# A change to a kernel

A Trainium2 kernel in Tile for eight cores. Each change is traced through the code before it is run; then its result is given, and at the end why.

## The inputs

From the reference program:

~~~python
kernel_name = 'mk_flamingo_gated_d2_seqx_r8_c36bc8'
~~~

The reference program's inputs, by name, type and shape, before any split over the cores:

~~~text
x: bfloat16 [8, 56, 128]
ctx_1024: bfloat16 [8, 1500, 128]
g_xattn: bfloat16 [2]
g_ffn: bfloat16 [2]
L0_xattn_Wq: bfloat16 [128, 128]
L0_xattn_bq: bfloat16 [128]
L0_xattn_Wk: bfloat16 [128, 128]
L0_xattn_bk: bfloat16 [128]
L0_xattn_Wv: bfloat16 [128, 128]
L0_xattn_bv: bfloat16 [128]
L0_xattn_Wo: bfloat16 [128, 128]
L0_xattn_bo: bfloat16 [128]
L0_ffn_Wr: bfloat16 [128, 8]
L0_ffn_W1: bfloat16 [8, 128, 512]
L0_ffn_b1: bfloat16 [8, 512]
L0_ffn_W2: bfloat16 [8, 512, 128]
L0_ffn_b2: bfloat16 [8, 128]
L1_xattn_Wk: bfloat16 [128, 128]
L1_xattn_Wv: bfloat16 [128, 128]
L1_xattn_bv: bfloat16 [128]
L1_xattn_Wq: bfloat16 [128, 128]
L1_xattn_bq: bfloat16 [128]
L1_xattn_Wo: bfloat16 [128, 128]
L1_xattn_bo: bfloat16 [128]
L1_ffn_w1: bfloat16 [512, 128]
L1_ffn_conv_w: bfloat16 [512, 1, 3]
L1_ffn_conv_b: bfloat16 [512]
L1_ffn_w2: bfloat16 [128, 512]
~~~

## The kernel

This version passes the check below. Lines that stand in the diff are not repeated here, as marked.

~~~python
import numpy as np
import ml_dtypes
import concourse.bass as bass
import concourse.tile as tile
from concourse import mybir
F32 = mybir.dt.float32
BF = mybir.dt.bfloat16
F16 = mybir.dt.float16
ALU = mybir.AluOpType
ACT = mybir.ActivationFunctionType
AX = mybir.AxisListType
S = 56
D = 128
H = 16
E = 8
NT = 12
KT = 125
NK = 1500
EPS = 1e-5
MAGIC = 12582912.0
LNEXP = "natural_log_exp_and_others"
def input_shard_spec():
    b = ("core_a", "core_b", "hbm")
    return {"x": (b, None, None), "ctx_1024": (b, None, None)}
def kernel(tc, ins, outs):
    nc = tc.nc
    V, A, G, T = nc.vector, nc.scalar, nc.gpsimd, nc.tensor
    out = outs[0]
    p = np.arange(128)
    cb = np.zeros((128, 128 + 448), np.float32)
    cb[:, 0:128] = np.arange(128)[None, :]
    diag = np.full((128, E, S), 99.0, np.float32)
    for t in range(S):
        diag[t, :, t] = np.arange(E)
    cb[:, 128:] = diag.reshape(128, -1)
    const_b = nc.inline_tensor(cb.astype(ml_dtypes.bfloat16), "const_b")
    with (
        tc.sbuf_pool(name="w", bufs=1) as wp,
# ... lines 39 to 45 stand in the diff
        def st(name, shape, dt=F32):
            return sp.tile(shape, dt, name=name)
        def mps(name, shape, dt=F32):
            return pm.tile(shape, dt, name=name, tag="m")
        sched = tc.manual_schedule()
        sched.__enter__()
        x_sb = W("x_sb", [S, D])
        ctx = W("ctx", [KT, NT, D])
        ctx_d = ins["ctx_1024"][0].rearrange("(p t) d -> p t d", t=NT)
        wq, wk, wv, wo = (W("w" + n, [D, D]) for n in "qkvo")
# ... lines 56 to 118 stand in the diff
            o, n, _ = ro[nm_]
# ... lines 120 to 148 stand in the diff
            A.activation(l[:], src, ACT.Ln, bias=epsc[0:S], scale=scale)
            r = st(name + "_r", [S, 1])
            A.activation(r[:], l[:], ACT.Exp, scale=-0.5)
            return r
        def stats(name, ap):
            b6 = st(name + "_b6", [S, 6])
            V.bn_stats(b6[:], ap)
# ... lines 156 to 214 stand in the diff
            for w in range(2):
                for i in range(4):
                    for j in range(4):
                        lw = (vvX[:, t, :] if w == 0 else onX[:])[:, 136 * i + 32 * j:136 * i + 32 * j + 32]
                        h = 4 * j + i
# ... lines 220 to 255 stand in the diff
        tg = W("tg", [128, 4], F32)
        A.activation(tg[:], tg_ps[:], ACT.Exp, scale=2.0)
# ... lines 258 to 266 stand in the diff
        bc2 = W("bc2", [128, 3])
        V.tensor_copy(bc2[:], bc2_ps[:])
        bvb = W("bvb", [128, 2, S])
        V.tensor_copy(bvb[:], bc2[:, 0:2].unsqueeze(2).to_broadcast([128, 2, S]))
        woX = W("woX", [D, 256])
        V.tensor_copy(woX[:, 0:128], wo[:])
        wst = W("wst", [D, 6], F32)
        V.bn_stats(wst[:], wo[:])
# ... lines 275 to 283 stand in the diff
        xr = W("xr", [S, 2, D], F32)
        V.scalar_tensor_tensor(xr[:, 0, :], c0_ps[:], tg[0:S, 0:1], x_sb[:], ALU.mult, ALU.add)
        xmv = stats("xr", xr[:, 0, :])
        V.tensor_scalar_sub(xr[:, 1, :], xr[:, 0, :], xmv[:, 0:1])
        wrs_ps = mps("wrs_ps", [128, E])
# ... lines 289 to 315 stand in the diff
        V.tensor_scalar(am[:], am_ps[:], 1.0 / 65536.0, 1e-5, ALU.mult, ALU.max)
        ws = W("ws", [128, 2], F32)
        V.reciprocal(ws[:], am[:])
        def ternary(name, src, k):
            a = W(name + "_a", [128, 512])
            b = W(name + "_b", [128, 512])
            V.tensor_scalar(a[:], src, ws[:, k:k + 1], 0.5, ALU.mult, ALU.is_gt)
            V.tensor_scalar(b[:], src, ws[:, k:k + 1], -0.5, ALU.mult, ALU.is_lt)
            t_ = W(name + "_t", [128, 512])
            V.tensor_tensor(t_[:], a[:], b[:], op=ALU.subtract)
            return t_
        t1 = ternary("t1", f1[:].rearrange("p c d -> p (c d)"), 0)
        cwf = W("cwf", [128, 4, 3], F32)
        V.tensor_scalar_mul(cwf[:], cw[:], am[:, 0:1])
        tks = []
        for k in range(3):
            tk = W("tk%d" % k, [128, 4, D])
# ... lines 333 to 572 stand in the diff
        xo = st("xo", [S, D], BF)
        V.scalar_tensor_tensor(xo[:], y2_ps[:], osc[:], x3[:], ALU.mult, ALU.add)
        sched.__exit__(None, None, None)
        every = W("every", [S, 8, D])
        with tc.collective(replica_groups=[list(range(8))], shared_outs=[every[:]], sems=1) as cc:
            (recv,) = cc.sems
            cc.remote_dma_broadcast_einops(every[:], xo[:], remote_sem=recv, repeat="R p f -> S p R f")
            cc.wait_inc(recv, 16, acquire=[every[:]])
        nc.sync.dma_start(out=out.rearrange("b s d -> s b d"), in_=every[:])
~~~

## The check

Each version is built for the chip and then run in the instruction-level simulator with its race detector on. The run must end, and the outputs must be finite and agree with the reference within bounds. A version can fail by a data race, a semaphore race, a deadlock, NaN or inf, wrong values, a read of memory that it has not written, or a refusal by the build. The simulator fills memory that was never written with NaN and refuses most reads of bytes that still belong to an earlier tile. Tile gives a tile its slot at its first write; tiles of one tag take their slots in the order in which the code first writes them, while other ready work may be reordered; a deadlock over slots is found when the kernel is built.

## Change 1, to the kernel above

~~~diff
--- before.py
+++ after.py
@@ -39,7 +39,7 @@
         tc.sbuf_pool(name="s", bufs=1) as sp,
         tc.psum_pool(name="psc", bufs=2) as psc,
         tc.psum_pool(name="pacc", bufs=1) as pacc,
-        tc.psum_pool(name="pm", bufs=2) as pm,
+        tc.psum_pool(name="pm", bufs=3) as pm,
     ):
         def W(name, shape, dt=BF):
             return wp.tile(shape, dt, name=name)
@@ -56,63 +56,42 @@
         cB = W("cB", [128, 576])
         dma = nc.sync.dma_start
         dma(out=x_sb[:], in_=ins["x"][0])
-        dma(out=ctx[:, 0:4, :], in_=ctx_d[:, 0:4, :])
+        dma(out=ctx[:, 0:2, :], in_=ctx_d[:, 0:2, :])
         dma(out=wk[:], in_=ins["L0_xattn_Wk"][:, :])
-        dma(out=ctx[:, 4:8, :], in_=ctx_d[:, 4:8, :])
         dma(out=wq[:], in_=ins["L0_xattn_Wq"][:, :])
-        dma(out=ctx[:, 8:12, :], in_=ctx_d[:, 8:12, :])
+        dma(out=ctx[:, 2:6, :], in_=ctx_d[:, 2:6, :])
         dma(out=wv[:], in_=ins["L0_xattn_Wv"][:, :])
+        dma(out=ctx[:, 6:12, :], in_=ctx_d[:, 6:12, :])
         dma(out=wo[:], in_=ins["L0_xattn_Wo"][:, :])
         wr = W("wr", [D, E])
         dma(out=wr[:], in_=ins["L0_ffn_Wr"][:, :])
         lwk, lwv, lwq, lwo = (W("l" + n, [D, D]) for n in ("wk", "wv", "wq", "wo"))
-        for t_, k_ in ((lwk, "Wk"), (lwq, "Wq"), (lwo, "Wo"), (lwv, "Wv")):
-            dma(out=t_[:], in_=ins["L1_xattn_" + k_][:, :])
-        dma(out=cB[:], in_=const_b[:, :])
         f1 = W("f1", [128, 4, D])
         f2 = W("f2", [D, 512])
         cw = W("cw", [128, 4, 3])
         dma(out=f1[:], in_=ins["L1_ffn_w1"].rearrange("(p c) d -> p c d", c=4))
         dma(out=f2[:], in_=ins["L1_ffn_w2"][:, :])
         dma(out=cw[:], in_=ins["L1_ffn_conv_w"].rearrange("(p c) o k -> p c (o k)", c=4))
-        b1 = W("b1", [128, 512])
-        b2 = W("b2", [128, D])
+        for t_, k_ in ((lwk, "Wk"), (lwq, "Wq"), (lwo, "Wo"), (lwv, "Wv")):
+            dma(out=t_[:], in_=ins["L1_xattn_" + k_][:, :])
+        dma(out=cB[:], in_=const_b[:, :])
         w1 = W("w1", [D, E, 512])
         w2 = W("w2", [128, E, 4, D])
         w1d = ins["L0_ffn_W1"].rearrange("e d f -> d e f")
         w2d = ins["L0_ffn_W2"].rearrange("e (p c) d -> p e c d", c=4)
-        ones_b = W("ones_b", [128, 128])
-        V.memset(ones_b[:], 1.0)
-        epsc = W("epsc", [128, 1], F32)
-        V.memset(epsc[:], EPS)
-        V.memset(b1[:], 0.0)
-        V.memset(b2[:], 0.0)
-        idb_t = W("idb", [128, 128])
-        G.affine_select(out=idb_t[:], in_=ones_b[:], pattern=[[-1, 128]], compare_op=ALU.is_equal,
-                        fill=0.0, base=0, channel_multiplier=1)
-        idb = idb_t[:]
-        rows = W("rows", [1, 6 * 128 + 512 + 4])
+        for i in range(4):
+            dma(out=w1[:, 2 * i:2 * i + 2], in_=w1d[:, 2 * i:2 * i + 2])
+        for i in range(4):
+            dma(out=w2[:, 2 * i:2 * i + 2], in_=w2d[:, 2 * i:2 * i + 2])
+        row_list = [
+            ("bq", "L0_xattn_bq", 128), ("gx", "g_xattn", 2), ("gf", "g_ffn", 2), ("bv", "L0_xattn_bv", 128),
+            ("bo", "L0_xattn_bo", 128), ("bv1", "L1_xattn_bv", 128), ("bq1", "L1_xattn_bq", 128),
+            ("bo1", "L1_xattn_bo", 128), ("cvb", "L1_ffn_conv_b", 512),
+        ]
+        rows = W("rows", [1, sum(n for _, _, n in row_list)])
         ro = {}
         off = 0
-        row_list = []
-        for nm_, key, n in [
-            ("bq", "L0_xattn_bq", 128), ("bk", "L0_xattn_bk", 128),
-            ("gx", "g_xattn", 2), ("gf", "g_ffn", 2), ("bv", "L0_xattn_bv", 128), ("bo", "L0_xattn_bo", 128),
-            ("bv1", "L1_xattn_bv", 128), ("bq1", "L1_xattn_bq", 128), ("bo1", "L1_xattn_bo", 128),
-            ("cvb", "L1_ffn_conv_b", 512),
-        ]:
-            if off + n > 6 * 128 + 516:
-                break
-            row_list.append((nm_, key, off, n))
-            off += n
-        rows = W("rows2", [1, off + 512])
-        off = 0
-        for nm_, key, n in [
-            ("bq", "L0_xattn_bq", 128), ("bk", "L0_xattn_bk", 128),
-            ("gx", "g_xattn", 2), ("gf", "g_ffn", 2), ("bv", "L0_xattn_bv", 128), ("bo", "L0_xattn_bo", 128),
-            ("bv1", "L1_xattn_bv", 128), ("bq1", "L1_xattn_bq", 128), ("bo1", "L1_xattn_bo", 128),
-            ("cvb", "L1_ffn_conv_b", 512),
-        ]:
+        for nm_, key, n in row_list:
             ro[nm_] = (off, n, key)
             off += n
         def row(nm_):
@@ -120,29 +99,64 @@
             return rows[0:1, o:o + n]
         def load_row(nm_, eng=G):
             eng.dma_start(out=row(nm_), in_=ins[ro[nm_][2]][:].unsqueeze(0))
+        ones_b = W("ones_b", [128, 128])
+        V.memset(ones_b[:], 1.0)
+        epsc = W("epsc", [128, 1], F32)
+        V.memset(epsc[:], EPS)
+        ctxT = W("ctxT", [D, 1504])
+        V.memset(ctxT[:, NK:1504], 0.0)
+        kT = W("kT", [D, 1504])
+        V.memset(kT[:, NK:1504], 0.0)
+        vvX = W("vvX", [KT, NT, 576])
+        onX = W("onX", [KT, 576])
+        V.memset(vvX[:, 0:2], 0.0)
+        V.memset(onX[:], 0.0)
+        V.memset(onX[:].rearrange("p (i x) -> p i x", x=144)[:, :, 0:128]
+                 .rearrange("p i (j y) -> p i j y", y=32)[:, :, :, 0:8], 1.0)
+        idb_t = W("idb", [128, 128])
+        G.affine_select(out=idb_t[:], in_=ones_b[:], pattern=[[-1, 128]], compare_op=ALU.is_equal,
+                        fill=0.0, base=0, channel_multiplier=1)
+        idb = idb_t[:]
         load_row("bq")
-        load_row("bk")
         hm0 = W("hm0", [128, H, S])
         G.affine_select(out=hm0[:], in_=ones_b[:, 0:1].unsqueeze(2).to_broadcast([128, H, S]), pattern=[[-8, H], [0, S]],
                         compare_op=ALU.is_ge, fill=0.0, base=0, channel_multiplier=1)
         hmask = W("hmask", [128, H, S])
         G.affine_select(out=hmask[:], in_=hm0[:], pattern=[[8, H], [0, S]],
                         compare_op=ALU.is_ge, fill=0.0, base=7, channel_multiplier=-1)
+        G.memset(vvX[:, 2:6].bitcast(F32), 0.0)
+        G.memset(vvX[:, 6:12].bitcast(F32), 0.0)
         for nm_ in ("gx", "gf", "bv", "bo", "bv1", "bq1", "bo1", "cvb"):
             load_row(nm_)
-        vvX = W("vvX", [KT, NT, 576])
-        G.memset(vvX[:], 0.0)
-        onX = W("onX", [KT, 576])
-        G.memset(onX[:], 0.0)
-        G.memset(onX[:].rearrange("p (i x) -> p i x", x=144)[:, :, 0:128]
-                 .rearrange("p i (j y) -> p i j y", y=32)[:, :, :, 0:8], 1.0)
         idf_t = W("idf", [128, 128], F32)
         G.tensor_copy(idf_t[:], idb)
         idf = idf_t[:]
         ones_f = W("ones_f", [128, 128], F32)
         G.memset(ones_f[:], 1.0)
+        b1 = W("b1", [128, 512])
+        b2 = W("b2", [128, D])
+        G.memset(b1[:], 0.0)
+        G.memset(b2[:], 0.0)
         G.dma_start(out=b1[0:E, :], in_=ins["L0_ffn_b1"][:, :])
         G.dma_start(out=b2[0:E, :], in_=ins["L0_ffn_b2"][:, :])
+        cmat = W("cmat", [128, 128])
+        G.tensor_scalar(cmat[:], idb, -1.0 / D, None, ALU.add)
+        oh = W("oh", [S, 128])
+        G.memset(oh[:], 0.0)
+        ohs = W("ohs", [S, 128])
+        G.memset(ohs[:], 0.0)
+        idh = W("idh", [S, S], F16)
+        G.tensor_copy(idh[:], idb[0:S, 0:S])
+        xqT = W("xqT", [D, 58], BF)
+        G.memset(xqT[:], 0.0)
+        xc3 = W("xc3", [S, 129], F32)
+        G.memset(xc3[:, 128:129], float(1e-5 * np.sqrt(EPS)))
+        am2 = W("am2", [S, 3], F32)
+        G.memset(am2[:, 2:3], 1e-5)
+        m15 = W("m15", [128, 1], F32)
+        G.memset(m15[:], -1536.0)
+        cvb = W("cvb_r", [1, 4, 128])
+        G.tensor_copy(cvb[:], row("cvb").rearrange("o (p c) -> o c p", c=4))
         A.preload_act_table_set(LNEXP)
         def rstd(name, src, scale):
             l = st(name + "_ln", [S, 1])
@@ -156,59 +170,73 @@
             mv = st(name + "_mv", [S, 2])
             V.bn_aggr(mv[:], b6[:])
             return mv
-        ctxT = W("ctxT", [D, 1504])
-        V.memset(ctxT[:, NK:1504], 0.0)
-        kT = W("kT", [D, 1504])
-        V.memset(kT[:, NK:1504], 0.0)
+        CK = [(0, 2), (2, 4), (6, 4), (10, 2)]
+        def ctx_t(c):
+            t0, n = CK[c]
+            cps = mps("ctxT_ps", [128, 4, 128], BF)
+            for j in range(n):
+                T.transpose(cps[:, j, 0:KT], ctx[:, t0 + j, :], idb[0:KT, 0:KT])
+            return cps
+        def ctx_ev(c, cps, cp):
+            t0, n = CK[c]
+            cp(ctxT[:, KT * t0:KT * (t0 + n)].rearrange("p (j k) -> p j k", j=n), cps[:, 0:n, 0:KT])
+        def k_proj(c):
+            t0, n = CK[c]
+            kps = mps("k_ps", [128, 500])
+            T.matmul(kps[:, 0:KT * n], wk[:], ctxT[:, KT * t0:KT * (t0 + n)], start=True, stop=True)
+            return kps
+        def k_ev(c, kps, cp):
+            t0, n = CK[c]
+            cp(kT[:, KT * t0:KT * (t0 + n)], kps[:, 0:KT * n])
+        def v_proj(c):
+            t0, n = CK[c]
+            vps = mps("v_ps", [128, 4, 128])
+            for j in range(n):
+                t = t0 + j
+                T.matmul(vps[:, j, :], ctxT[:, KT * t:KT * t + 128], wv[:], start=True, stop=True)
+            for j in range(n):
+                dst = (vvX[:, t0 + j, :].rearrange("p (i x) -> p i x", x=144)[:, :, 0:128]
+                       .rearrange("p i (j y) -> p i j y", y=32)[:, :, :, 0:8])
+                V.tensor_copy(dst, vps[0:KT, j, :].rearrange("p (j i y) -> p i j y", j=4, i=4))
         mv = stats("l1", x_sb[:])
         r0 = rstd("l1", mv[:, 1:2], 1.0)
-        bcol_ps = mps("bcol_ps", [128, 2])
-        T.matmul(bcol_ps[:, 0:1], row("bq"), ones_b[0:1, 0:1], start=True, stop=True)
-        T.matmul(bcol_ps[:, 1:2], row("bk"), ones_b[0:1, 0:1], start=True, stop=True)
-        def ctx_t(c):
-            cps = mps("ctxT_ps", [128, 4, 128], BF)
-            for j in range(4):
-                T.transpose(cps[:, j, 0:KT], ctx[:, 4 * c + j, :], idb[0:KT, 0:KT])
-            return cps
-        def k_proj(c):
-            kps = mps("k_ps", [128, 500])
-            T.matmul(kps[:], wk[:], ctxT[:, 500 * c:500 * c + 500], start=True, stop=True)
-            return kps
-        def ctxT_dst(c):
-            return ctxT[:, 500 * c:500 * c + 500].rearrange("p (j k) -> p j k", j=4)
         cps = ctx_t(0)
-        V.tensor_copy(ctxT_dst(0), cps[:, :, 0:KT])
-        bcol = W("bcol", [128, 2], F32)
-        V.tensor_copy(bcol[:], bcol_ps[:])
+        ctx_ev(0, cps, V.tensor_copy)
         xh = st("xh", [S, D], BF)
         V.tensor_scalar(xh[:], x_sb[:], mv[:, 0:1], r0[:], ALU.subtract, ALU.mult)
+        kps = k_proj(0)
+        k_ev(0, kps, A.copy)
         xhT_ps = mps("xhT_ps", [128, S], BF)
         T.transpose(xhT_ps[:], xh[:], idb[0:S, 0:S])
         xhT = st("xhT", [D, S], BF)
         V.tensor_copy(xhT[:], xhT_ps[:])
-        kps = k_proj(0)
-        A.activation(kT[:, 0:500], kps[:], ACT.Identity, bias=bcol[:, 1:2])
         qT_ps = mps("qT_ps", [128, S])
-        T.matmul(qT_ps[:], wq[:], xhT[:], start=True, stop=True)
+        T.matmul(qT_ps[:], row("bq"), ones_b[0:1, 0:S], start=True, stop=False)
+        T.matmul(qT_ps[:], wq[:], xhT[:], start=False, stop=True)
         qT = st("qT", [D, S], BF)
-        V.tensor_scalar(qT[:], qT_ps[:], bcol[:, 0:1], float(1.0 / np.sqrt(8.0)), ALU.add, ALU.mult)
+        V.tensor_copy(qT[:], qT_ps[:])
         qblk = st("qblk", [D, H, S], BF)
         for hh in range(2):
             V.tensor_tensor(qblk[:, 8 * hh:8 * hh + 8, :], qT[:].unsqueeze(1).to_broadcast([D, 8, S]),
                             hmask[:, 8 * hh:8 * hh + 8, :], op=ALU.mult)
         cps = ctx_t(1)
-        A.copy(ctxT_dst(1), cps[:, :, 0:KT])
+        ctx_ev(1, cps, A.copy)
         sc_t = {}
         pT_t = {}
         acc = pacc.tile([128, 2, S], F32, name="acc", tag="acc")
+        SC0 = float(1.0 / np.sqrt(8.0))
         def scores(t):
             sc = psc.tile([128, 2, 512], F32, name="sc", tag="sc")
             for hh in range(2):
                 T.matmul(sc[:, hh, 0:448], kT[:, KT * t:KT * t + 128], qblk[:, 8 * hh:8 * hh + 8, :], start=True, stop=True)
             sc_t[t] = sc
-        def expo(t):
-            pT = wp.tile([KT, H * S], BF, name="pT", tag="pT", bufs=4)
-            A.activation(pT[:].rearrange("p (a b) -> p a b", a=2), sc_t[t][0:KT, :, 0:448], ACT.Exp)
+        def expo(t, split=False):
+            pT = wp.tile([KT, H * S], BF, name="pT", tag="pT", bufs=5)
+            if split:
+                for hh in range(2):
+                    A.activation(pT[:, 448 * hh:448 * hh + 448], sc_t[t][0:KT, hh, 0:448], ACT.Exp, scale=SC0)
+            else:
+                A.activation(pT[:].rearrange("p (a b) -> p a b", a=2), sc_t[t][0:KT, :, 0:448], ACT.Exp, scale=SC0)
             pT_t[t] = pT
         def pv(t):
             pT = pT_t[t]
@@ -220,36 +248,38 @@
                         T.matmul(acc[32 * j:32 * j + 32, w, :], lw, pT[:, S * h:S * h + S],
                                  start=(t == 0 and w == 0 and i == 0), stop=(t == NT - 1 and i == 3),
                                  tile_position=(0, 32 * j), skip_group_check=True)
-        def v_proj(c):
-            vps = mps("v_ps", [128, 4, 128])
-            for j in range(4):
-                t = 4 * c + j
-                T.matmul(vps[:, j, :], ctxT[:, KT * t:KT * t + 128], wv[:], start=True, stop=True)
-            for j in range(4):
-                dst = (vvX[:, 4 * c + j, :].rearrange("p (i x) -> p i x", x=144)[:, :, 0:128]
-                       .rearrange("p i (j y) -> p i j y", y=32)[:, :, :, 0:8])
-                V.tensor_copy(dst, vps[0:KT, j, :].rearrange("p (j i y) -> p i j y", j=4, i=4))
         scores(0)
-        expo(0)
+        expo(0, split=True)
+        kps = k_proj(1)
+        k_ev(1, kps, V.tensor_copy)
         scores(1)
         expo(1)
-        kps = k_proj(1)
-        V.tensor_scalar_add(kT[:, 500:1000], kps[:], bcol[:, 1:2])
         v_proj(0)
-        scores(2)
-        pv(0)
         cps = ctx_t(2)
-        V.tensor_copy(ctxT_dst(2), cps[:, :, 0:KT])
-        expo(2)
-        scores(3)
+        ctx_ev(2, cps, V.tensor_copy)
+        def pair(n):
+            if n < 5:
+                scores(2 * n + 2)
+                scores(2 * n + 3)
+            pv(2 * n)
+            pv(2 * n + 1)
+            if n < 5:
+                expo(2 * n + 2)
+                expo(2 * n + 3)
+        pair(0)
         kps = k_proj(2)
-        V.tensor_scalar_add(kT[:, 1000:1500], kps[:], bcol[:, 1:2])
-        pv(1)
+        k_ev(2, kps, V.tensor_copy)
         v_proj(1)
-        expo(3)
-        scores(4)
-        pv(2)
+        cps = ctx_t(3)
+        ctx_ev(3, cps, V.tensor_copy)
+        pair(1)
+        kps = k_proj(3)
+        k_ev(3, kps, V.tensor_copy)
         v_proj(2)
+        asum = W("asum", [128, 2], F32)
+        V.tensor_reduce(asum[:, 0:1], f1[:].rearrange("p c d -> p (c d)"), AX.X, ALU.add, apply_absolute_value=True)
+        pair(2)
+        v_proj(3)
         tg_ps = mps("tg_ps", [128, 4])
         o = ro["gx"][0]
         T.matmul(tg_ps[:], ones_b[0:1, :], rows[0:1, o:o + 4], start=True, stop=True)
@@ -258,9 +288,6 @@
         V.tensor_scalar_add(tg[:], tg[:], 1.0)
         V.reciprocal(tg[:], tg[:])
         V.tensor_scalar(tg[:], tg[:], -2.0, 1.0, ALU.mult, ALU.add)
-        expo(4)
-        scores(5)
-        pv(3)
         bc2_ps = mps("bc2_ps", [128, 3])
         for i, n_ in enumerate(("bv", "bv1", "bq1")):
             T.matmul(bc2_ps[:, i:i + 1], row(n_), ones_b[0:1, 0:1], start=True, stop=True)
@@ -275,9 +302,7 @@
         wst2 = W("wst2", [D, 2], F32)
         V.bn_aggr(wst2[:], wst[:])
         V.tensor_scalar_sub(woX[:, 128:256], wo[:], wst2[:, 0:1])
-        expo(5)
-        scores(6)
-        pv(4)
+        pair(3)
         c0_ps = mps("c0_ps", [S, 128])
         T.matmul(c0_ps[:], bvb[:, 0, :], wo[:], start=True, stop=False)
         T.matmul(c0_ps[:], ones_b[0:1, 0:S], row("bo"), start=False, stop=True)
@@ -289,27 +314,12 @@
         T.matmul(wrs_ps[:], ones_b[:], wr[:], start=True, stop=True)
         wrc = W("wrc", [D, E], F32)
         V.scalar_tensor_tensor(wrc[:], wrs_ps[:], -1.0 / D, wr[:], ALU.mult, ALU.add)
-        expo(6)
-        scores(7)
-        pv(5)
+        V.tensor_reduce(asum[:, 1:2], f2[:], AX.X, ALU.add, apply_absolute_value=True)
+        pair(4)
         xrT_ps = mps("xrT_ps", [128, S])
         T.transpose(xrT_ps[:], xr[:, 0, :], idf[0:S, 0:S])
         xrT = W("xrT", [D, S], F32)
         V.tensor_copy(xrT[:], xrT_ps[:])
-        M_ps = mps("M_ps", [128, 128])
-        T.matmul(M_ps[:], lwq[:], lwk[:], start=True, stop=True)
-        Mb = W("Mb", [D, D])
-        V.tensor_copy(Mb[:], M_ps[:])
-        asum = W("asum", [128, 2], F32)
-        V.tensor_reduce(asum[:, 0:1], f1[:].rearrange("p c d -> p (c d)"), AX.X, ALU.add, apply_absolute_value=True)
-        V.tensor_reduce(asum[:, 1:2], f2[:], AX.X, ALU.add, apply_absolute_value=True)
-        expo(7)
-        scores(8)
-        pv(6)
-        Ms_ps = mps("Ms_ps", [128, 128])
-        T.matmul(Ms_ps[:], ones_b[:], Mb[:], start=True, stop=True)
-        Mc = W("Mc", [D, D])
-        V.scalar_tensor_tensor(Mc[:], Ms_ps[:], -1.0 / D, Mb[:], ALU.mult, ALU.add)
         am_ps = mps("am_ps", [128, 2])
         T.matmul(am_ps[:], ones_f[:], asum[:], start=True, stop=True)
         am = W("am", [128, 2], F32)
@@ -333,240 +343,240 @@
             G.tensor_tensor(tk[:], t1[:].rearrange("p (c d) -> p c d", c=4),
                             cwf[:, :, k:k + 1].to_broadcast([128, 4, D]), op=ALU.mult)
             tks.append(tk)
-        t2 = ternary("t2", f2[:], 1)
-        expo(8)
-        scores(9)
-        pv(7)
+        fsc = W("fsc", [128, 1], F32)
+        V.tensor_scalar_mul(fsc[:], am[:, 1:2], tg[:, 3:4])
         bqk_ps = mps("bqk_ps", [128, 1])
         T.matmul(bqk_ps[:], lwk[:], bc2[:, 2:3], start=True, stop=True)
-        bqk = W("bqk", [D, 1], F32)
-        V.tensor_copy(bqk[:], bqk_ps[:])
+        bqk = W("bqk", [D, S])
+        V.tensor_copy(bqk[:], bqk_ps[:].to_broadcast([D, S]))
+        pair(5)
+        rec = st("rec", [128, S])
+        V.reciprocal(rec[:], acc[:, 1, :])
+        nm = st("nm", [128, S], BF)
+        V.tensor_tensor(nm[:], acc[:, 0, :], rec[:], op=ALU.mult)
+        M_ps = mps("M_ps", [128, 128])
+        T.matmul(M_ps[:], lwq[:], lwk[:], start=True, stop=True)
+        Mb = W("Mb", [D, D])
+        A.copy(Mb[:], M_ps[:])
         woT_ps = mps("woT_ps", [128, 128], BF)
         T.transpose(woT_ps[:], lwo[:], idb)
         lwoT = W("lwoT", [D, D])
-        V.tensor_copy(lwoT[:], woT_ps[:])
-        expo(9)
-        scores(10)
-        pv(8)
+        A.copy(lwoT[:], woT_ps[:])
+        x1_ps = mps("x1_ps", [S, 128])
+        T.matmul(x1_ps[:], nm[:], woX[:, 128:256], start=True, stop=True)
+        x1T_ps = mps("x1T_ps", [128, S])
+        T.matmul(x1T_ps[:], woX[:, 0:128], nm[:], start=True, stop=True)
+        xc1 = st("xc1", [S, D], BF)
+        V.scalar_tensor_tensor(xc1[:], x1_ps[:], tg[0:S, 0:1], xr[:, 1, :], ALU.mult, ALU.add)
+        x1T = st("x1T", [D, S])
+        V.scalar_tensor_tensor(x1T[:], x1T_ps[:], tg[:, 0:1], xrT[:], ALU.mult, ALU.add)
+        Mc_ps = mps("Mc_ps", [128, 128])
+        T.matmul(Mc_ps[:], cmat[:], Mb[:], start=True, stop=True)
+        rl_ps = pacc.tile([S, E], F32, name="rl_ps", tag="acc")
+        T.matmul(rl_ps[:], x1T[:], wrc[:], start=True, stop=True)
         N_ps = mps("N_ps", [128, 128])
         T.matmul(N_ps[:], lwv[:], lwoT[:], start=True, stop=True)
-        Nb = W("Nb", [D, 256])
-        V.tensor_copy(Nb[:, 0:128], N_ps[:])
-        nst = W("nst", [D, 6], F32)
-        V.bn_stats(nst[:], N_ps[:])
-        nst2 = W("nst2", [D, 2], F32)
-        V.bn_aggr(nst2[:], nst[:])
-        V.tensor_scalar_sub(Nb[:, 128:256], N_ps[:], nst2[:, 0:1])
         c1_ps = mps("c1_ps", [S, 128])
         T.matmul(c1_ps[:], bvb[:, 1, :], lwoT[:], start=True, stop=False)
         T.matmul(c1_ps[:], ones_b[0:1, 0:S], row("bo1"), start=False, stop=True)
+        sq = st("sq", [S, D])
+        ss1 = st("ss1", [S, 1])
+        A.activation(sq[:], xc1[:], ACT.Square, accum_out=ss1[:])
+        r1 = rstd("l2", ss1[:], 1.0 / D)
+        m8 = st("m8", [S, 8])
+        V.max(m8[:], rl_ps[:])
+        ix = st("ix", [S, 8], mybir.dt.uint32)
+        V.max_index(ix[:], m8[:], rl_ps[:])
+        z0 = st("z0", [S, E])
+        V.tensor_scalar_sub(z0[:], rl_ps[:], m8[:, 0:1])
+        ixf = st("ixf", [S, 1])
+        V.tensor_copy(ixf[:], ix[:, 0:1])
+        ex = st("ex", [S, E])
+        esum = st("esum", [S, 1])
+        A.activation(ex[:], z0[:], ACT.Exp, scale=r1[:], accum_out=esum[:])
+        A.preload_act_table(ACT.Gelu)
+        G.tensor_scalar(oh[:, 0:E], cB[0:S, 0:E], ixf[:], None, ALU.is_equal)
+        B1 = st("B1", [S, E, S], BF)
+        xm_ps = mps("xm_ps", [128, E, S])
+        xm = st("xm", [D, E, S], BF)
+        for g in range(2):
+            V.tensor_scalar(B1[:, 4 * g:4 * g + 4].rearrange("p e t -> p (e t)"), cB[0:S, 128 + 224 * g:352 + 224 * g],
+                            ixf[:], r1[:], ALU.is_equal, ALU.mult)
+            T.matmul(xm_ps[:, 4 * g:4 * g + 4], xc1[:], B1[:, 4 * g:4 * g + 4], start=True, stop=True)
+        sr = st("sr", [S, 1])
+        V.reciprocal(sr[:], esum[:])
+        V.tensor_copy(xm[:, 0:4], xm_ps[:, 0:4])
+        V.tensor_copy(xm[:, 4:8], xm_ps[:, 4:8])
+        V.tensor_scalar_mul(sr[:], sr[:], tg[0:S, 2:3])
+        G.tensor_scalar(ohs[:, 0:E], oh[:, 0:E], sr[:], None, ALU.mult)
+        B2 = st("B2", [S, E, S], BF)
+        V.tensor_scalar(B2[:].rearrange("p e t -> p (e t)"), cB[0:S, 128:576], ixf[:], sr[:], ALU.is_equal, ALU.mult)
+        h_ps = psc.tile([128, 2, 512], F32, name="h_ps", tag="sc")
+        w1v = w1[:].rearrange("d e (p c) -> d e c p", c=4)
+        b1v = b1[:].rearrange("e (p c) -> e c p", c=4)
+        oT_ps = pacc.tile([128, 2, S], F32, name="oT_ps", tag="acc")
+        oT = st("oT", [128, 2, S], BF)
+        mk = st("mk", [128, E, S], BF)
+        hg = st("hg", [128, 4, S], BF)
+        def h_ap(c):
+            return h_ps[:, c % 2, 64 * (c // 2):64 * (c // 2) + S]
+        def w1_mm(c):
+            for e in range(E):
+                T.matmul(h_ap(c), w1v[:, e, c, :], xm[:, e, :], start=(e == 0), stop=False, skip_group_check=True)
+        def b1_mm(c):
+            T.matmul(h_ap(c), b1v[:, c, :], oT[:, 0, :], start=False, stop=True, skip_group_check=True)
+        T.matmul(oT_ps[:, 0, :], oh[:], idb[0:S, 0:S], start=True, stop=True, skip_group_check=True)
+        V.tensor_copy(oT[:, 0, :], oT_ps[:, 0, :])
+        w1_mm(0)
+        b1_mm(0)
+        A.activation(hg[:, 0, :], h_ap(0), ACT.Gelu)
+        mk_ps = mps("mk_ps", [128, E, S])
+        T.matmul(mk_ps[:], ones_b[0:S, :], B2[:], start=True, stop=True)
+        T.matmul(oT_ps[:, 1, :], ohs[:], idb[0:S, 0:S], start=True, stop=True, skip_group_check=True)
+        A.copy(mk[:, 4:8], mk_ps[:, 4:8])
+        V.tensor_copy(mk[:, 0:4], mk_ps[:, 0:4])
+        V.tensor_copy(oT[:, 1, :], oT_ps[:, 1, :])
+        x2T_ps = mps("x2T_ps", [128, S])
+        T.matmul(x2T_ps[:], idf, x1T[:], start=True, stop=False)
+        hm = st("hm", [128, 4, E, S], BF)
+        def w2_mm(c):
+            for e in range(E):
+                T.matmul(x2T_ps[:], w2[:, e, c, :], hm[:, c, e, :], start=False, stop=(c == 3 and e == E - 1))
+        for c in range(4):
+            if c < 3:
+                w1_mm(c + 1)
+                b1_mm(c + 1)
+                A.activation(hg[:, c + 1, :], h_ap(c + 1), ACT.Gelu)
+            if c == 2:
+                T.matmul(x2T_ps[:], b2[:], oT[:, 1, :], start=False, stop=False)
+            V.tensor_tensor(hm[:, c], hg[:, c, :].unsqueeze(1).to_broadcast([128, E, S]), mk[:], op=ALU.mult)
+            w2_mm(c)
+        Mc = W("Mc", [D, D])
+        A.copy(Mc[:], Mc_ps[:])
+        A.preload_act_table_set(LNEXP)
+        s1 = psc.tile([128, 2, 512], F32, name="s1", tag="sc")
+        def s1_ap(t):
+            return s1[:, t // 8, S * (t % 8):S * (t % 8) + S]
+        x2Tb = st("x2Tb", [D, S], BF)
+        V.tensor_copy(x2Tb[:], x2T_ps[:])
+        x2T = st("x2T", [D, S])
+        V.tensor_copy(x2T[:], x2T_ps[:])
+        xcT_ps = mps("xcT_ps", [128, S])
+        T.matmul(xcT_ps[:], cmat[:], x2Tb[:], start=True, stop=True)
+        q1_ps = mps("q1_ps", [128, S])
+        T.matmul(q1_ps[:], Mc[:], x2Tb[:], start=True, stop=True)
+        sqT = st("sqT", [D, S], BF)
+        A.activation(sqT[:], xcT_ps[:], ACT.Square)
+        ss2_ps = mps("ss2_ps", [128, S])
+        T.matmul(ss2_ps[:], ones_b[:], sqT[:], start=True, stop=True)
+        lnT = st("lnT", [D, S])
+        A.activation(lnT[:], ss2_ps[:], ACT.Ln, bias=epsc[:], scale=1.0 / D)
+        r2b = st("r2b", [D, S])
+        A.activation(r2b[:], lnT[:], ACT.Exp, scale=-0.5)
+        qT1 = st("qT1", [D, S], BF)
+        V.tensor_tensor(qT1[:], q1_ps[:], r2b[:], op=ALU.mult)
+        for t in range(NT):
+            T.matmul(s1_ap(t), ctxT[:, KT * t:KT * t + 128], bqk[:], start=True, stop=False, skip_group_check=True)
+        x2_ps = mps("x2_ps", [S, 128])
+        T.transpose(x2_ps[:], x2T[:], idf)
+        p1 = st("p1", [KT, NT, S], BF)
+        for t in range(NT):
+            T.matmul(s1_ap(t), ctxT[:, KT * t:KT * t + 128], qT1[:], start=False, stop=True, skip_group_check=True)
+            if t % 4 == 3:
+                g = t // 4
+                o = S * 4 * (g % 2)
+                A.activation(p1[:, 4 * g:4 * g + 4, :].rearrange("p t s -> p (t s)"), s1[0:KT, g // 2, o:o + 224],
+                             ACT.Exp, scale=float(1.0 / np.sqrt(128.0)))
         c1 = W("c1", [S, D], F32)
         V.tensor_scalar_mul(c1[:], c1_ps[:], tg[0:S, 1:2])
-        expo(10)
-        scores(11)
-        pv(9)
+        Nb = W("Nb", [D, 256])
+        V.tensor_scalar_mul(Nb[:, 0:128], N_ps[:], tg[:, 1:2])
+        nst = W("nst", [D, 6], F32)
+        V.bn_stats(nst[:], Nb[:, 0:128])
+        nst2 = W("nst2", [D, 2], F32)
+        V.bn_aggr(nst2[:], nst[:])
+        V.tensor_scalar_sub(Nb[:, 128:256], Nb[:, 0:128], nst2[:, 0:1])
+        x2r = st("x2r", [S, 2, D])
+        V.tensor_tensor(x2r[:, 0, :], x2_ps[:], c1[:], op=ALU.add)
+        mv2b = stats("x2r", x2r[:, 0, :])
+        V.tensor_scalar_sub(x2r[:, 1, :], x2r[:, 0, :], mv2b[:, 0:1])
         w1k = W("w1k", [D, 3, 4, 128])
         def w1k_build(k):
             wps = mps("w1k_ps", [128, 4, 128], BF)
             for c in range(4):
                 T.transpose(wps[:, c, :], tks[k][:, c, :], idb)
             V.tensor_copy(w1k[:, k], wps[:])
-        w1k_build(0)
-        expo(11)
-        pv(10)
-        w2T = W("w2T", [128, 4, D])
-        w2ps = mps("w2T_ps", [128, 4, 128], BF)
-        for c in range(4):
-            T.transpose(w2ps[:, c, :], t2[:].rearrange("p (a c) -> p a c", c=4)[:, :, c], idb)
-        V.tensor_copy(w2T[:], w2ps[:])
-        fsc = W("fsc", [128, 1], F32)
-        V.tensor_scalar_mul(fsc[:], am[:, 1:2], tg[:, 3:4])
-        cvb = W("cvb_r", [1, 4, 128])
-        G.tensor_copy(cvb[:], row("cvb").rearrange("o (p c) -> o c p", c=4))
-        xqT = st("xqT", [D, 58], BF)
-        G.memset(xqT[:], 0.0)
-        for i in range(4):
-            dma(out=w1[:, 2 * i:2 * i + 2], in_=w1d[:, 2 * i:2 * i + 2])
-        for i in range(4):
-            dma(out=w2[:, 2 * i:2 * i + 2], in_=w2d[:, 2 * i:2 * i + 2])
-        pv(11)
-        rec = st("rec", [128, S])
-        V.reciprocal(rec[:], acc[:, 1, :])
-        nm = st("nm", [128, S], BF)
-        V.tensor_tensor(nm[:], acc[:, 0, :], rec[:], op=ALU.mult)
-        x1T_ps = mps("x1T_ps", [128, S])
-        T.matmul(x1T_ps[:], woX[:, 0:128], nm[:], start=True, stop=True)
-        x1_ps = mps("x1_ps", [S, 128])
-        T.matmul(x1_ps[:], nm[:], woX[:, 128:256], start=True, stop=True)
-        x1T = st("x1T", [D, S])
-        V.scalar_tensor_tensor(x1T[:], x1T_ps[:], tg[:, 0:1], xrT[:], ALU.mult, ALU.add)
-        xc1 = st("xc1", [S, D], BF)
-        V.scalar_tensor_tensor(xc1[:], x1_ps[:], tg[0:S, 0:1], xr[:, 1, :], ALU.mult, ALU.add)
-        rl_ps = mps("rl_ps", [S, E])
-        T.matmul(rl_ps[:], x1T[:], wrc[:], start=True, stop=True)
-        sq = st("sq", [S, D])
-        ss1 = st("ss1", [S, 1])
-        A.activation(sq[:], xc1[:], ACT.Square, accum_out=ss1[:])
-        r1 = rstd("l2", ss1[:], 1.0 / D)
-        rl = st("rl", [S, E])
-        V.tensor_copy(rl[:], rl_ps[:])
-        m8 = st("m8", [S, 8])
-        V.max(m8[:], rl[:])
-        ix = st("ix", [S, 8], mybir.dt.uint32)
-        V.max_index(ix[:], m8[:], rl[:])
-        ixf = st("ixf", [S, 1])
-        V.tensor_copy(ixf[:], ix[:, 0:1])
-        nb = st("nb", [S, 1])
-        V.tensor_scalar(nb[:], m8[:, 0:1], r1[:], -1.0, ALU.mult, ALU.mult)
-        B1 = st("B1", [S, E, S], BF)
-        V.tensor_scalar(B1[:].rearrange("p e t -> p (e t)"), cB[0:S, 128:576], ixf[:], r1[:], ALU.is_equal, ALU.mult)
-        xm_ps = mps("xm_ps", [128, E, S])
-        T.matmul(xm_ps[:], xc1[:], B1[:], start=True, stop=True)
-        ex = st("ex", [S, E])
-        esum = st("esum", [S, 1])
-        A.activation(ex[:], rl[:], ACT.Exp, bias=nb[:], scale=r1[:], accum_out=esum[:])
-        xm = st("xm", [D, E, S], BF)
-        V.tensor_copy(xm[:, 0:4], xm_ps[:, 0:4])
-        A.copy(xm[:, 4:8], xm_ps[:, 4:8])
-        A.preload_act_table(ACT.Gelu)
-        sr = st("sr", [S, 1])
-        V.reciprocal(sr[:], esum[:])
-        V.tensor_scalar_mul(sr[:], sr[:], tg[0:S, 2:3])
-        B2 = st("B2", [S, E, S], BF)
-        V.tensor_scalar(B2[:].rearrange("p e t -> p (e t)"), cB[0:S, 128:576], ixf[:], sr[:], ALU.is_equal, ALU.mult)
-        oh = st("oh", [S, 128], BF)
-        V.tensor_scalar(oh[:], cB[0:S, 0:128], ixf[:], None, ALU.is_equal)
-        IS = st("IS", [S, 2, S], BF)
-        V.tensor_copy(IS[:, 0, :], idb[0:S, 0:S])
-        V.tensor_scalar_mul(IS[:, 1, :], idb[0:S, 0:S], sr[:])
-        h_ps = [psc.tile([128, 2, 512], F32, name="h_ps%d" % g, tag="sc") for g in range(2)]
-        w1v = w1[:].rearrange("d e (p c) -> d e c p", c=4)
-        b1v = b1[:].rearrange("e (p c) -> e c p", c=4)
-        mk_ps = mps("mk_ps", [128, E, S])
-        oT_ps = pacc.tile([128, 2, S], F32, name="oT_ps", tag="acc")
-        oT = st("oT", [128, 2, S], BF)
-        mk = st("mk", [128, E, S], BF)
-        def w1_mm(g, e):
-            for cc in range(2):
-                T.matmul(h_ps[g][:, cc, 0:S], w1v[:, e, 2 * g + cc, :], xm[:, e, :], start=(e == 0), stop=False)
-        def b1_mm(g):
-            for cc in range(2):
-                T.matmul(h_ps[g][:, cc, 0:S], b1v[:, 2 * g + cc, :], oT[:, 0, :], start=False, stop=True)
-        for e in range(E):
-            w1_mm(0, e)
-        T.matmul(mk_ps[:], ones_b[0:S, :], B2[:], start=True, stop=True)
-        T.matmul(oT_ps[:], oh[:], IS[:], start=True, stop=True)
-        V.tensor_copy(oT[:], oT_ps[:])
-        V.tensor_copy(mk[:], mk_ps[:])
-        for e in range(4):
-            w1_mm(1, e)
-        b1_mm(0)
-        hg = st("hg", [128, 4, S], BF)
-        A.activation(hg[:, 0:2, :], h_ps[0][:, :, 0:S], ACT.Gelu)
-        for e in range(4, E):
-            w1_mm(1, e)
-        b1_mm(1)
-        A.activation(hg[:, 2:4, :], h_ps[1][:, :, 0:S], ACT.Gelu)
-        A.preload_act_table_set(LNEXP)
-        hm = st("hm", [128, 4, E, S], BF)
-        x2T_ps = mps("x2T_ps", [128, S])
-        T.matmul(x2T_ps[:], b2[:], oT[:, 1, :], start=True, stop=False)
-        for c in range(4):
-            V.tensor_tensor(hm[:, c], hg[:, c, :].unsqueeze(1).to_broadcast([128, E, S]), mk[:], op=ALU.mult)
-            for e in range(E):
-                T.matmul(x2T_ps[:], w2[:, e, c, :], hm[:, c, e, :], start=False, stop=(c == 3 and e == E - 1))
-        x2T = st("x2T", [D, S])
-        V.tensor_tensor(x2T[:], x2T_ps[:], x1T[:], op=ALU.add)
-        x2Tb = st("x2Tb", [D, S], BF)
-        V.tensor_tensor(x2Tb[:], x2T_ps[:], x1T[:], op=ALU.add)
-        x2_ps = mps("x2_ps", [S, 128])
-        T.transpose(x2_ps[:], x2T[:], idf)
-        qr_ps = pacc.tile([S, 128], F32, name="qr_ps", tag="acc")
-        T.matmul(qr_ps[:], x2Tb[:], Mc[:], start=True, stop=True)
-        mv2 = stats("l3", x2_ps[:])
-        qr = st("qr", [S, D], BF)
-        A.copy(qr[:], qr_ps[:])
-        r2 = rstd("l3", mv2[:, 1:2], 1.0)
-        x2r = st("x2r", [S, 2, D])
-        V.tensor_tensor(x2r[:, 0, :], x2_ps[:], c1[:], op=ALU.add)
-        Dr = st("Dr", [S, S], BF)
-        V.tensor_scalar_mul(Dr[:], idb[0:S, 0:S], r2[:])
-        qT1_ps = mps("qT1_ps", [128, S])
-        T.matmul(qT1_ps[:], qr[:], Dr[:], start=True, stop=True)
-        qT1 = st("qT1", [D, S], BF)
-        V.tensor_scalar_add(qT1[:], qT1_ps[:], bqk[:])
-        for k in (1, 2):
+        for k in range(3):
             w1k_build(k)
-        mv2b = stats("x2r", x2r[:, 0, :])
-        V.tensor_scalar_sub(x2r[:, 1, :], x2r[:, 0, :], mv2b[:, 0:1])
-        s1 = psc.tile([128, 2, 512], F32, name="s1", tag="sc")
-        p1 = st("p1", [KT, NT, S], BF)
         u_ps = pacc.tile([128, S], F32, name="u_ps", tag="acc")
         d_ps = mps("d_ps", [S, 1])
-        for hh in range(2):
-            for j in range(6):
-                t = 6 * hh + j
-                T.matmul(s1[:, hh, 56 * j:56 * j + 56], ctxT[:, KT * t:KT * t + 128], qT1[:], start=True, stop=True)
-            A.activation(p1[:, 6 * hh:6 * hh + 6, :].rearrange("p t s -> p (t s)"), s1[0:KT, hh, 0:336], ACT.Exp,
-                         scale=float(1.0 / np.sqrt(128.0)))
-        for hh in range(2):
-            for t in range(6 * hh, 6 * hh + 6):
+        for g in range(3):
+            for t in range(4 * g, 4 * g + 4):
                 T.matmul(u_ps[:], ctx[:, t, :], p1[:, t, :], start=(t == 0), stop=(t == NT - 1))
-        for t in range(NT):
-            T.matmul(d_ps[:], p1[:, t, :], ones_b[0:KT, 0:1], start=(t == 0), stop=(t == NT - 1))
+            for t in range(4 * g, 4 * g + 4):
+                T.matmul(d_ps[:], p1[:, t, :], ones_b[0:KT, 0:1], start=(t == 0), stop=(t == NT - 1))
         ub = st("ub", [D, S], BF)
         V.tensor_copy(ub[:], u_ps[:])
         y_ps = mps("y_ps", [S, 256])
         T.matmul(y_ps[:], ub[:], Nb[:], start=True, stop=True)
         rd = st("rd", [S, 1])
         V.reciprocal(rd[:], d_ps[:])
-        V.tensor_scalar_mul(rd[:], rd[:], tg[0:S, 1:2])
-        f_ps = psc.tile([S, 512], F32, name="f_ps", tag="sc")
-        T.matmul(f_ps[:], ones_b[0:1, 0:S], cvb[:].rearrange("o c p -> o (c p)"), start=True, stop=False)
-        xc3 = st("xc3", [S, D])
-        V.scalar_tensor_tensor(xc3[:], y_ps[:, 128:256], rd[:], x2r[:, 1, :], ALU.mult, ALU.add)
+        f_ps = psc.tile([S, 2, 512], F32, name="f_ps", tag="sc")
+        for hh in range(2):
+            T.matmul(f_ps[:, hh, 0:256], ones_b[0:1, 0:S], cvb[:, 2 * hh:2 * hh + 2].rearrange("o c p -> o (c p)"),
+                     start=True, stop=False)
+        V.scalar_tensor_tensor(xc3[:, 0:128], y_ps[:, 128:256], rd[:], x2r[:, 1, :], ALU.mult, ALU.add)
         amx = st("amx", [S, 1])
         V.tensor_reduce(amx[:], xc3[:], AX.X, ALU.max, apply_absolute_value=True)
         ss3 = st("ss3", [S, 1])
-        A.activation(sq[:], xc3[:], ACT.Square, accum_out=ss3[:])
+        A.activation(sq[:], xc3[:, 0:128], ACT.Square, accum_out=ss3[:])
         r3 = rstd("l4", ss3[:], 1.0 / D)
         A.preload_act_table(ACT.Silu)
+        ic3 = st("ic3", [S, 1])
+        V.reciprocal(ic3[:], amx[:])
+        q0 = st("q0", [S, D])
+        V.tensor_scalar(q0[:], xc3[:, 0:128], ic3[:], 127.0, ALU.mult, ALU.mult)
+        q1b = st("q1b", [S, D], BF)
+        V.tensor_scalar(q1b[:], q0[:], MAGIC, -MAGIC, ALU.add, ALU.add)
         cc3 = st("cc3", [S, 1])
-        V.tensor_scalar(cc3[:], amx[:], 1.0 / 127.0, float(1e-5 * np.sqrt(EPS) / 127.0), ALU.mult, ALU.max)
-        ic3 = st("ic3", [S, 1])
-        V.reciprocal(ic3[:], cc3[:])
-        q1 = st("q1", [S, D])
-        V.tensor_scalar(q1[:], xc3[:], ic3[:], MAGIC, ALU.mult, ALU.add)
-        q1b = st("q1b", [S, D], BF)
-        V.tensor_scalar(q1b[:], q1[:], -MAGIC, 127.0, ALU.add, ALU.min)
+        V.tensor_scalar(cc3[:], amx[:], 1.0 / 127.0, r3[:], ALU.mult, ALU.mult)
         Dq = st("Dq", [S, S], BF)
-        V.tensor_scalar(Dq[:], idb[0:S, 0:S], cc3[:], r3[:], ALU.mult, ALU.mult)
+        V.tensor_scalar_mul(Dq[:], idb[0:S, 0:S], cc3[:])
+        w2T = W("w2T", [128, 4, D])
         xq_ps = mps("xq_ps", [128, S])
         T.matmul(xq_ps[:], q1b[:], Dq[:], start=True, stop=True)
         V.tensor_copy(xqT[:, 1:57], xq_ps[:])
-        for k in range(3):
-            T.matmul(f_ps[:], xqT[:, k:k + S], w1k[:, k].rearrange("d c p -> d (c p)"), start=False, stop=(k == 2))
+        sl = st("sl", [S, 512])
+        for hh in range(2):
+            for k in range(3):
+                T.matmul(f_ps[:, hh, 0:256], xqT[:, k:k + S], w1k[:, k, 2 * hh:2 * hh + 2].rearrange("d c p -> d (c p)"),
+                         start=False, stop=(k == 2))
+            A.activation(sl[:, 256 * hh:256 * hh + 256], f_ps[:, hh, 0:256], ACT.Silu)
+        t2 = ternary("t2", f2[:], 1)
+        w2ps = mps("w2T_ps", [128, 4, 128], BF)
+        for c in range(4):
+            T.transpose(w2ps[:, c, :], t2[:].rearrange("p (a c) -> p a c", c=4)[:, :, c], idb)
         x3 = st("x3", [S, D])
         V.scalar_tensor_tensor(x3[:], y_ps[:, 0:128], rd[:], x2r[:, 0, :], ALU.mult, ALU.add)
-        sl = st("sl", [S, 512])
-        A.activation(sl[:], f_ps[:], ACT.Silu)
-        am2 = st("am2", [S, 1])
-        V.tensor_reduce(am2[:], sl[:], AX.X, ALU.max, apply_absolute_value=True)
+        for hh in range(2):
+            V.tensor_reduce(am2[:, hh:hh + 1], sl[:, 256 * hh:256 * hh + 256], AX.X, ALU.max, apply_absolute_value=True)
+        A.copy(w2T[:], w2ps[:])
         cc4 = st("cc4", [S, 1])
-        V.tensor_scalar(cc4[:], am2[:], 1.0 / 127.0, 1e-5 / 127.0, ALU.mult, ALU.max)
+        am2j = st("am2j", [S, 3])
+        V.tensor_scalar(am2j[:], am2[:], 1.0 / 127.0, None, ALU.mult, ALU.max, accum_out=cc4[:])
         ic4 = st("ic4", [S, 1])
         V.reciprocal(ic4[:], cc4[:])
         q2 = st("q2", [S, 4, 128], F16)
-        V.tensor_scalar(q2[:].rearrange("s c p -> s (c p)"), sl[:], ic4[:], 1536.0, ALU.mult, ALU.add)
+        q2T = st("q2T", [128, 4, S], BF)
+        for hh in range(2):
+            V.tensor_scalar(q2[:, 2 * hh:2 * hh + 2].rearrange("s c p -> s (c p)"), sl[:, 256 * hh:256 * hh + 256],
+                            ic4[:], 1536.0, ALU.mult, ALU.add)
+            q2T_ps = mps("q2T_ps", [128, 2, S], F16)
+            for c in range(2):
+                T.transpose(q2T_ps[:, c, :], q2[:, 2 * hh + c, :], idh[:])
+            A.activation(q2T[:, 2 * hh:2 * hh + 2], q2T_ps[:], ACT.Identity, bias=m15[:])
         osc = st("osc", [S, 1])
         V.tensor_scalar_mul(osc[:], cc4[:], fsc[0:S])
-        q2T_ps = mps("q2T_ps", [128, 4, S], F16)
-        idh = W("idh", [S, S], F16)
-        G.tensor_copy(idh[:], idb[0:S, 0:S])
-        for c in range(4):
-            T.transpose(q2T_ps[:, c, :], q2[:, c, :], idh[:])
-        q2T = st("q2T", [128, 4, S], BF)
-        V.tensor_scalar(q2T[:], q2T_ps[:], -1536.0, 127.0, ALU.add, ALU.min)
         y2_ps = mps("y2_ps", [S, 128])
         for c in range(4):
             T.matmul(y2_ps[:], q2T[:, c, :], w2T[:, c, :], start=(c == 0), stop=(c == 3))
~~~

### Trace

1. The hunks in order.
 - Pool: `pm` goes from 2 to 3 slots.
 - Loads: `ctx` is cut 2/4/6 tiles; `w1`, `w2` move early; one `rows`, without `bk`.
 - Constants: memsets move and split; `cmat`, `ohs`, `m15` are new, and `oh`, `idh`, `xc3`, `am2` move up.
 - Layer 0 attention: chunks `CK`, tiles in pairs, the scale moved into Exp, `pT` at 5.
 - Middle: `Mc_ps`, `N_ps`, `c1_ps` are written early and read late; `rl_ps` uses tag `acc`.
 - Experts: one `h_ps`, with `x1T` folded into `x2T_ps`.
 - Layer 1: `bqk` is accumulated into `s1`; `f_ps` covers two banks; `q2` goes in halves.

2. PSUM space. `psc` tiles are [128,2,512] fp32, 4096 bytes, two banks, times 2 = 4. `pacc` takes 1 and `pm` takes 3. The sum is 8 of 8 banks, and every `mps` shape is at most 2 KiB. The banks fit.

3. Chunk overrun. `ctxT[:, KT * t:KT * t + 128]` and the same slice of `kT` read three columns past a tile.
 - t=1 reads 125..252, and chunk 0 ends at 249. `k_ev(1, ...)` stands before `scores(1)`, and `ctx_ev(1, ...)` before `v_proj(0)`.
 - t=5 reads to 752, and chunk 1 ends at 749. `k_ev(2, ...)` precedes `pair(1)`, which issues `scores(5)`; `ctx_ev(2, ...)` precedes `v_proj(1)`.
 - t=9 reads to 1252. `k_ev(3, ...)` precedes `pair(3)`, and `ctx_ev(3, ...)` precedes `v_proj(2)`.
 - t=11 reads to 1502, covered by the memset of `NK:1504`.
 No unwritten column is read.

4. Pair loop. `pair(0)` writes scores 2 and 3 after `expo(0)` and `expo(1)` have been issued; `pair(4)` writes scores 10 and 11; `pair(5)` writes none. pv 0,1 use `v_proj(0)`, 2..5 use `v_proj(1)`, 6..9 use `v_proj(2)`, and 10,11 use `v_proj(3)`, each issued earlier. At most four `pT` are needed against 5. The loop closes.

5. Algebra of layer 0. Dropping `bk` adds the same q·bk to every key of a query, so softmax removes it. `bq` enters `qT_ps` with start=True and wq follows with start=False in one group. `scale=SC0` replaces the earlier multiplication. `gx` and `gf` remain adjacent in `row_list`, so `rows[0:1, o:o + 4]` still holds four gates.

6. New constants. `vvX[:, 2:6].bitcast(F32)` turns 576 bf16 into 288 words, all zero. `cmat` holds 127/128 and -1/128, both exact in bf16. `oh`, `ohs`, `xqT` are filled by GpSimd in SBUF before the later partial writes, which Tile orders. Column 128 of `xc3` and column 2 of `am2` supply the floors that `ALU.max` supplied. Both columns are written before their reductions.

7. Slots of tag `m`. Does `xm_ps` find one? `Mc_ps`, `N_ps`, `c1_ps` are written one after another and can fill all three slots. Their readers stand far below: `A.copy(Mc[:], Mc_ps[:])` after the Gelu work, which itself needs `xm_ps`, and the `c1` and `Nb` lines after `p1`. In strict code order this is a cycle. By the check's rule only first writes within a tag keep code order, while other ready work may move. The Mc copy needs only `Mc_ps`; `c1` needs `c1_ps` and `tg`; `Nb` needs `N_ps` and `tg`. All are ready once those matmuls finish, so the slots can be released before `xm_ps`. What `tc.manual_schedule()` restricts is not printed. A deadlock therefore stays possible, though no printed line forces it.

8. Later `m` slots. `xm_ps`, `mk_ps`, `x2T_ps` are each read by ready copies. `y_ps` lives until `x3`, beside `xq_ps` and `w2ps`; `q2T_ps` follows the `x3` line. These agree with code order. Tag `acc` passes through `acc`, `rl_ps`, `oT_ps`, `u_ps`, each read before the next.

9. Expert banks. `h_ap(0)` and `h_ap(2)` share bank 0, and 1 and 3 share bank 1. The start of c=2 comes after c=0 has its stop, so no open sum is lost. The two `oT_ps` matmuls do not accumulate. `x2T_ps` starts with `idf` times `x1T`, which equals the removed addition. `V.max_index` takes one PSUM tensor, `rl_ps`; the other input, `m8`, is in SBUF.

10. `s1` accumulation. Do the start flags survive? `s1_ap(t)` puts t=0..7 in bank 0 and t=8..11 in bank 1. The first loop issues `bqk[:], start=True, stop=False` for every t. The Trainium skill's PSUM page says a starting matmul clears written-bits over the whole bank in the quadrants it writes. After the loop only t=7 and t=11 hold set bits. The second loop's start=False at t=0 finds a clear bit and overwrites, so the `bqk` term is lost for 0..6 and 8..10. `skip_group_check=True` silences the group check. This is a real fault, finite and without any uninitialised read.

11. Size of that fault. The lost term is the key-side bias logit of `bq1`, divided by sqrt(128), for ten of twelve tiles. If `L1_xattn_bq` is zero, nothing changes. If it is small, the logits move slightly, the average runs over 1500 keys, and `tg[:, 1:2]` scales the result before the residual. The input values and bounds are not printed. Visibility is therefore undecided, with a small effect likelier.

12. Layer 1 remainder. `Nb` and `c1` carry the gate that `rd` carried before. `q1_ps` is the former `qr` transposed, and `r2b` is the reciprocal deviation on all partitions. `q0` lies within ±127, so rounding needs no clamp; `q2` at 1536 plus at most 127 rounds to integers in fp16. `f_ps` starts once in each of two banks, and each Silu half reads its own.

13. Weighing. The lost `bqk` term occurs on every schedule but probably stays inside the bounds; the slot cycle depends on reordering that the check allows. The riskiest new access is `xm_ps` taking a slot, closed by the readiness of `A.copy(Mc[:], Mc_ps[:])`. The forecast is a pass, held with limited confidence; wrong values or a slot deadlock would be the ways to miss.

Verdict before the run: it passes the check (chance of passing: 52 in 100).

### Result

The version deadlocked.

~~~text
concourse.bass_interp.DeadlockException: Deadlock detected!
Tile xm_ps_860 (needed by I-863, InstMatmult from kernel.py::405) is waiting for a slot of tag 'm' of pool 'pm' (bufs=3); all of that tag's slots are held by Mc_ps_830, N_ps_834, c1_ps_836.
If the tiles on a line above must be live at the same time, raise bufs= for their tag or give some of them another tag.
Core 0, ins I-865, InstMatmult from kernel.py::405 deadlocked waiting for instruction I-863, InstMatmult from kernel.py::405 to start in instruction I-865
Core 0, ins I-868, InstTensorCopy from kernel.py::408 deadlocked waiting for instruction I-863, InstMatmult from kernel.py::405 to complete in instruction I-868
Core 0, ins I-868, InstTensorCopy from kernel.py::408 deadlocked waiting for instruction I-865, InstMatmult from kernel.py::405 to complete in instruction I-868
Core 0, ins I-869, InstTensorCopy from kernel.py::409 deadlocked waiting for instruction I-865, InstMatmult from kernel.py::405 to complete in instruction I-869
Core 0, ins I-869, InstTensorCopy from kernel.py::409 deadlocked waiting for instruction I-868, InstTensorCopy from kernel.py::408 to start in instruction I-869
Core 0, ins I-870, InstTensorScalarPtr from kernel.py::410 deadlocked waiting for instruction I-869, InstTensorCopy from kernel.py::409 to start in instruction I-870
Core 0, ins I-871, InstTensorScalarPtr from kernel.py::411 deadlocked waiting for instruction I-870, InstTensorScalarPtr from kernel.py::410 to complete in instruction I-871
Core 0, ins I-873, InstTensorScalarPtr from kernel.py::413 deadlocked waiting for instruction I-870, InstTensorScalarPtr from kernel.py::410 to complete in instruction I-873
Core 0, ins I-879, InstMatmult from kernel.py::428 deadlocked waiting for instruction I-865, InstMatmult from kernel.py::405 to start in instruction I-879
Core 0, ins I-880, InstTensorCopy from kernel.py::429 deadlocked waiting for instr
~~~

## Trying a fix

Step 7 found the cycle: `xm_ps_860` needs one of three `m` slots, held by `Mc_ps_830`, `N_ps_834`, `c1_ps_836`. Their readers must stand before the `xm_ps` matmul. Step 10's separate loss of the `bqk` term needs one start per `s1` bank. The message is cut at I-880.

~~~diff
--- before.py
+++ after.py
@@ -373,4 +373,6 @@
         Mc_ps = mps("Mc_ps", [128, 128])
         T.matmul(Mc_ps[:], cmat[:], Mb[:], start=True, stop=True)
+        Mc = W("Mc", [D, D])
+        A.copy(Mc[:], Mc_ps[:])
         rl_ps = pacc.tile([S, E], F32, name="rl_ps", tag="acc")
         T.matmul(rl_ps[:], x1T[:], wrc[:], start=True, stop=True)
@@ -380,4 +382,8 @@
         T.matmul(c1_ps[:], bvb[:, 1, :], lwoT[:], start=True, stop=False)
         T.matmul(c1_ps[:], ones_b[0:1, 0:S], row("bo1"), start=False, stop=True)
+        Nb = W("Nb", [D, 256])
+        V.tensor_scalar_mul(Nb[:, 0:128], N_ps[:], tg[:, 1:2])
+        c1 = W("c1", [S, D], F32)
+        V.tensor_scalar_mul(c1[:], c1_ps[:], tg[0:S, 1:2])
         sq = st("sq", [S, D])
         ss1 = st("ss1", [S, 1])
@@ -452,6 +458,4 @@
             V.tensor_tensor(hm[:, c], hg[:, c, :].unsqueeze(1).to_broadcast([128, E, S]), mk[:], op=ALU.mult)
             w2_mm(c)
-        Mc = W("Mc", [D, D])
-        A.copy(Mc[:], Mc_ps[:])
         A.preload_act_table_set(LNEXP)
         s1 = psc.tile([128, 2, 512], F32, name="s1", tag="sc")
@@ -477,5 +481,5 @@
         V.tensor_tensor(qT1[:], q1_ps[:], r2b[:], op=ALU.mult)
         for t in range(NT):
-            T.matmul(s1_ap(t), ctxT[:, KT * t:KT * t + 128], bqk[:], start=True, stop=False, skip_group_check=True)
+            T.matmul(s1_ap(t), ctxT[:, KT * t:KT * t + 128], bqk[:], start=(t % 8 == 0), stop=False, skip_group_check=True)
         x2_ps = mps("x2_ps", [S, 128])
         T.transpose(x2_ps[:], x2T[:], idf)
@@ -488,8 +492,4 @@
                 A.activation(p1[:, 4 * g:4 * g + 4, :].rearrange("p t s -> p (t s)"), s1[0:KT, g // 2, o:o + 224],
                              ACT.Exp, scale=float(1.0 / np.sqrt(128.0)))
-        c1 = W("c1", [S, D], F32)
-        V.tensor_scalar_mul(c1[:], c1_ps[:], tg[0:S, 1:2])
-        Nb = W("Nb", [D, 256])
-        V.tensor_scalar_mul(Nb[:, 0:128], N_ps[:], tg[:, 1:2])
         nst = W("nst", [D, 6], F32)
         V.bn_stats(nst[:], Nb[:, 0:128])
~~~

The three moved readers need only earlier matmuls and `tg`, so all three `m` slots can be released before `xm_ps`. Later, `q1_ps` is live beside `xcT_ps` and then beside `ss2_ps`, which three slots hold. Starts at t=0 and t=8 clear each `s1` bank once, and the other columns overwrite, then accumulate. The PSUM total stays at eight banks. The remaining risk is a hidden numerical or memory fault elsewhere in the large change. Chance of passing: 80 in 100.

The patched version passed the check.

The run confirms that the patched version builds and passes; it was not run on a chip. The slot patch cures the cycle. It gives up the late reads: the `Nb` and `c1` multiplies now precede `V.max(m8[:], rl_ps[:])`. The `s1` hunk was not run alone. "Their readers must stand before" is too strong: the `N_ps` and `c1_ps` matmuls could instead move down to their readers.

## Why change 1 failed

A tile keeps its slot until every access to it is done, and the kernel has entered `tc.manual_schedule()`. The message shows issue order being kept on the vector engine: each of two neighbouring instructions waits for the one before it "to start". A reader that stands on its engine below work which needs the slot therefore cannot free it, though its data are ready.

Before the change the readers protected these lines. `Nb` and `c1` were written just after the matmuls of `N_ps` and `c1_ps`, and `Mc` was built just after its own, all before `xm_ps`.

The printed part of the message stops before the readers themselves. Their place in the cycle is read from code order, and the repair agrees with it.

On a chip. The build stops while the instructions are being ordered, so no program exists and nothing reaches a chip.

The trace in hindsight. Step 7 wrote "In strict code order this is a cycle", then closed the matter with "so the slots can be released before `xm_ps`". That assumed that the readers would be hoisted past earlier work on their engines. `sched.__enter__()` is printed, with the exit only after `xo`, and it pointed to the written order. Step 8's "each read by ready copies" is right about the place of the `xm_ps` copies, but they never run, since `xm_ps` gets no slot. Step 13 rested its pass on step 7. Step 12 also slips: `c1` was multiplied by `tg[0:S, 1:2]` before the change too, so only `Nb` takes over the gate from `rd`.

Step 10 was sound by the Trainium skill's PSUM page, though no run shows the loss. The patched version does not have it, since `start=(t % 8 == 0)` starts each bank once. Step 11's "a small effect likelier" depends on input values and bounds that are not printed, and no run tested it.

To carry over. When a change under `tc.manual_schedule()` writes tiles of one tag early and reads them late, count the unread tiles of the tag at each later first write, and follow every reader in written order on its engine. Readiness of a reader's data does not free a slot if the reader is queued behind work that needs that slot.
